# Reordering of the prologue timeline (adaLN products, weight folds, first projections and head transposes) with a new PSUM bank assignment for two adaLN products

A Trainium2 kernel in raw Bass, reviewed for correctness before it was run.

## The reference

~~~python
import numpy as np
import jax
import jax.numpy as jnp
def _softmax(x, axis=-1):
    return jax.nn.softmax(x, axis=axis)
def _gelu(x):
    return jax.nn.gelu(x, approximate=True)
def _silu(x):
    return jax.nn.silu(x)
def _sigmoid(x):
    return jax.nn.sigmoid(x)
def _layernorm(x, axis=-1, eps=1e-05):
    m = jnp.mean(x, axis=axis, keepdims=True)
    v = jnp.var(x, axis=axis, keepdims=True)
    return (x - m) / jnp.sqrt(v + eps)
def _scatter_add(tgt, idx, src, axis=0):
    return tgt.at[idx].add(src)
def _segment_sum(src, seg, n):
    return jax.ops.segment_sum(src, seg, n)
kernel_name = 'mk_cond_resid_d1_seqx_r4_689616'
def setup_inputs(seed: int=0):
    np.random.seed(seed)
    _w = jnp.asarray
    def _rec_inputs():
        import jax
        import jax.numpy as jnp
        _rk = jax.random.key(seed)
        x = -5.13e-06 + 0.01765 * jax.random.normal(jax.random.fold_in(_rk, 1), (2, 1024, 256), jnp.float32)
        _lenS = 1024 - jax.random.randint(jax.random.fold_in(_rk, 7), (2,), 0, max(1, 1024 // 4) + 1, jnp.int32)
        _lenS2 = 1024 - jax.random.randint(jax.random.fold_in(_rk, 8), (2,), 0, max(1, 1024 // 4) + 1, jnp.int32)
        cond_1024 = 0.0061147 + 1.02565 * jax.random.normal(jax.random.fold_in(_rk, 11), (2, 256), jnp.float32)
        return (x, cond_1024)
    x, cond_1024 = _rec_inputs()
    def _L0_cond_setup():
        import math
        import jax, jax.numpy as jnp
        import numpy as np
        EPS = 1e-07
        MAX_TANH_ARG = 1.0 - 1e-05
        def _norm(x):
            return jnp.sqrt(jnp.sum(x * x, axis=-1, keepdims=True)).clip(EPS)
        def logmap0(x):
            n = _norm(x)
            return jnp.arctanh(jnp.clip(n, EPS, MAX_TANH_ARG)) * x / n
        def expmap0(v):
            n = _norm(v)
            return jnp.tanh(n) * v / n
        def mobius_add(x, y):
            x2 = jnp.sum(x * x, -1, keepdims=True)
            y2 = jnp.sum(y * y, -1, keepdims=True)
            xy = jnp.sum(x * y, -1, keepdims=True)
            num = (1 + 2 * xy + y2) * x + (1 - x2) * y
            den = (1 + 2 * xy + x2 * y2).clip(EPS)
            return num / den
        def plin(x, w, b):
            return expmap0(logmap0(x) @ w + b)
        def layer_norm(x, eps=1e-06):
            m = x.mean(-1, keepdims=True)
            v = ((x - m) ** 2).mean(-1, keepdims=True)
            return (x - m) / jnp.sqrt(v + eps)
        def _beta(a, b):
            return math.exp(math.lgamma(a) + math.lgamma(b) - math.lgamma(a + b))
        D, H, FF = (256, 16, 1024)
        HD = D // H
        BETA_N = _beta(D / 2, 0.5)
        BETA_H = _beta(HD / 2, 0.5)
        def _to_heads(p):
            B, S, _ = p.shape
            t = logmap0(p).reshape(B, S, H, HD) * (BETA_H / BETA_N)
            return expmap0(jnp.transpose(t, (0, 2, 1, 3)))
        def _from_heads(ph):
            B, _, S, _ = ph.shape
            t = logmap0(ph) * (BETA_N / BETA_H)
            t = jnp.transpose(t, (0, 2, 1, 3)).reshape(B, S, D)
            return expmap0(t)
        key = jax.random.key(seed)
        ks = jax.random.split(key, 20)
        B, S = (4, 256)
        x = expmap0(0.02 * jax.random.normal(ks[0], (B, S, D), jnp.float32))
        t_emb = jax.random.normal(ks[1], (B, 1, D), jnp.float32)
        g = lambda k, sh: 0.02 * jax.random.normal(k, sh, jnp.float32)
        return {'x': x, 't_emb': t_emb, 'w_q': g(ks[2], (D, D)), 'b_q': jnp.zeros((D,), jnp.float32), 'w_k': g(ks[3], (D, D)), 'b_k': jnp.zeros((D,), jnp.float32), 'w_v': g(ks[4], (D, D)), 'b_v': jnp.zeros((D,), jnp.float32), 'w_o': g(ks[5], (D, D)), 'b_o': jnp.zeros((D,), jnp.float32), 'w_f1': g(ks[6], (D, FF)), 'b_f1': jnp.zeros((FF,), jnp.float32), 'w_f2': g(ks[7], (FF, D)), 'b_f2': jnp.zeros((D,), jnp.float32), 'w_ada': g(ks[8], (D, 6 * D)), 'b_ada': jnp.zeros((6 * D,), jnp.float32)}
    _L0_cond_all = _L0_cond_setup()
    _L0_cond_in = {k: v for k, v in _L0_cond_all.items() if k in ('w_q', 'b_q', 'w_k', 'b_k', 'w_v', 'b_v', 'w_o', 'b_o', 'w_f1', 'b_f1', 'w_f2', 'b_f2', 'w_ada', 'b_ada')}
    del _L0_cond_all
    return {'x': x, 'cond_1024': cond_1024, 'L0_cond_w_q': _L0_cond_in['w_q'], 'L0_cond_b_q': _L0_cond_in['b_q'], 'L0_cond_w_k': _L0_cond_in['w_k'], 'L0_cond_b_k': _L0_cond_in['b_k'], 'L0_cond_w_v': _L0_cond_in['w_v'], 'L0_cond_b_v': _L0_cond_in['b_v'], 'L0_cond_w_o': _L0_cond_in['w_o'], 'L0_cond_b_o': _L0_cond_in['b_o'], 'L0_cond_w_f1': _L0_cond_in['w_f1'], 'L0_cond_b_f1': _L0_cond_in['b_f1'], 'L0_cond_w_f2': _L0_cond_in['w_f2'], 'L0_cond_b_f2': _L0_cond_in['b_f2'], 'L0_cond_w_ada': _L0_cond_in['w_ada'], 'L0_cond_b_ada': _L0_cond_in['b_ada']}
def reference(x, cond_1024, L0_cond_w_q, L0_cond_b_q, L0_cond_w_k, L0_cond_b_k, L0_cond_w_v, L0_cond_b_v, L0_cond_w_o, L0_cond_b_o, L0_cond_w_f1, L0_cond_b_f1, L0_cond_w_f2, L0_cond_b_f2, L0_cond_w_ada, L0_cond_b_ada):
    import jax
    import jax.numpy as jnp
    def _L0_cond_ref(x, t_emb, w_q, b_q, w_k, b_k, w_v, b_v, w_o, b_o, w_f1, b_f1, w_f2, b_f2, w_ada, b_ada):
        import math
        import jax, jax.numpy as jnp
        import numpy as np
        EPS = 1e-07
        MAX_TANH_ARG = 1.0 - 1e-05
        def _norm(x):
            return jnp.sqrt(jnp.sum(x * x, axis=-1, keepdims=True)).clip(EPS)
        def logmap0(x):
            n = _norm(x)
            return jnp.arctanh(jnp.clip(n, EPS, MAX_TANH_ARG)) * x / n
        def expmap0(v):
            n = _norm(v)
            return jnp.tanh(n) * v / n
        def mobius_add(x, y):
            x2 = jnp.sum(x * x, -1, keepdims=True)
            y2 = jnp.sum(y * y, -1, keepdims=True)
            xy = jnp.sum(x * y, -1, keepdims=True)
            num = (1 + 2 * xy + y2) * x + (1 - x2) * y
            den = (1 + 2 * xy + x2 * y2).clip(EPS)
            return num / den
        def plin(x, w, b):
            return expmap0(logmap0(x) @ w + b)
        def layer_norm(x, eps=1e-06):
            m = x.mean(-1, keepdims=True)
            v = ((x - m) ** 2).mean(-1, keepdims=True)
            return (x - m) / jnp.sqrt(v + eps)
        def _beta(a, b):
            return math.exp(math.lgamma(a) + math.lgamma(b) - math.lgamma(a + b))
        D, H, FF = (256, 16, 1024)
        HD = D // H
        BETA_N = _beta(D / 2, 0.5)
        BETA_H = _beta(HD / 2, 0.5)
        def _to_heads(p):
            B, S, _ = p.shape
            t = logmap0(p).reshape(B, S, H, HD) * (BETA_H / BETA_N)
            return expmap0(jnp.transpose(t, (0, 2, 1, 3)))
        def _from_heads(ph):
            B, _, S, _ = ph.shape
            t = logmap0(ph) * (BETA_N / BETA_H)
            t = jnp.transpose(t, (0, 2, 1, 3)).reshape(B, S, D)
            return expmap0(t)
        ada = t_emb @ w_ada + b_ada
        sh_msa, sc_msa, g_msa, sh_mlp, sc_mlp, g_mlp = jnp.split(ada, 6, axis=-1)
        residual = x
        xn = layer_norm(logmap0(x))
        xm = expmap0(xn * (1 + sc_msa) + sh_msa)
        q = _to_heads(plin(xm, w_q, b_q))
        k = _to_heads(plin(xm, w_k, b_k))
        v = _to_heads(plin(xm, w_v, b_v))
        qt, kt, vt = (logmap0(q), logmap0(k), logmap0(v))
        scores = jnp.einsum('bhqd,bhkd->bhqk', qt, kt) / math.sqrt(HD)
        attn = jax.nn.softmax(scores, axis=-1)
        out_h = expmap0(jnp.einsum('bhqk,bhkd->bhqd', attn, vt))
        attn_out = plin(_from_heads(out_h), w_o, b_o)
        attn_t = g_msa * logmap0(attn_out)
        x = mobius_add(residual, expmap0(attn_t))
        residual = x
        xn = layer_norm(logmap0(x))
        xm = expmap0(xn * (1 + sc_mlp) + sh_mlp)
        ff = plin(plin(xm, w_f1, b_f1), w_f2, b_f2)
        ff_t = g_mlp * logmap0(ff)
        return mobius_add(residual, expmap0(ff_t))
    x = x + _L0_cond_ref(x, cond_1024[:, None, :], L0_cond_w_q, L0_cond_b_q, L0_cond_w_k, L0_cond_b_k, L0_cond_w_v, L0_cond_b_v, L0_cond_w_o, L0_cond_b_o, L0_cond_w_f1, L0_cond_b_f1, L0_cond_w_f2, L0_cond_b_f2, L0_cond_w_ada, L0_cond_b_ada)
    return x
_drawn_inputs = setup_inputs
def setup_inputs(seed=0):
    import zlib
    import numpy as np
    out = dict(_drawn_inputs(seed))
    spreads = {'L0_cond_b_q': (0.0, 0.8),
     'L0_cond_b_k': (0.0, 0.8),
     'L0_cond_b_v': (0.0, 0.1),
     'L0_cond_b_o': (0.0, 0.1),
     'L0_cond_b_f1': (0.0, 0.1),
     'L0_cond_b_f2': (0.0, 0.1),
     'L0_cond_b_ada': (0.0, 0.1)}
    factors = {'L0_cond_w_q': 8.0, 'L0_cond_w_k': 8.0}
    for name, (base, spread) in spreads.items():
        noise = np.random.default_rng([zlib.crc32(name.encode()), seed]).standard_normal(out[name].shape)
        drawn = base * np.exp(spread * noise) if base else spread * noise
        out[name] = jnp.asarray(drawn.astype(out[name].dtype))
    for name, factor in factors.items():
        out[name] = (out[name] * factor).astype(out[name].dtype)
    return out
~~~

## The kernel before

This version passed the check below.

Parts that the change does not touch are left out, as marked.

~~~python
import math
from contextlib import ExitStack
import numpy as np
import concourse.bass as bass
from concourse import mybir
F32 = mybir.dt.float32
F16 = mybir.dt.float16
I32 = mybir.dt.int32
ALU = mybir.AluOpType
ACT = mybir.ActivationFunctionType
AX_X = mybir.AxisListType.X
P = 128
B, S, D, H, FF = 2, 1024, 256, 16, 1024
HD = D // H
KD = D // P
KF = FF // P
TILES = B * S // P
TB = TILES // B
CH = 2
HG = 4
RING = 3
QW = 512
GROUPS = B * (S // QW) * (H // HG)
KT = S // P
KTU = 2
UNITS = GROUPS * KT * KTU
UT = QW // P
LAYER_UNITS = TILES // UT
EPS = 1e-7
EPS2 = EPS * EPS
MAX_TANH = float(np.float32(1.0 - 1e-5))
A = math.atanh(MAX_TANH)
def _beta(a, b):
    return math.exp(math.lgamma(a) + math.lgamma(b) - math.lgamma(a + b))
C = _beta(HD / 2, 0.5) / _beta(D / 2, 0.5)
assert C * C > H and A * A / math.sqrt(HD) < 60
SH1, SC1, G1, SH2, SC2, G2 = range(6)
def _atanh_series():
    w = (0.5 - 0.5 * np.cos(np.pi * (np.arange(2000) + 0.5) / 2000)) / 9
    fit = np.polynomial.chebyshev.Chebyshev.fit(w, np.arctanh(np.sqrt(w)) / np.sqrt(w), 4)
    return [float(c) for c in fit.convert(kind=np.polynomial.Polynomial).coef]
ATANH = _atanh_series()
def group(g):
    n = H // HG
    return g // (2 * n), g // n % 2, g % n
def key_tile_order():
    first = [(g, kt) for part in (range(0, 4), range(4, 6), range(6, KT)) for g in range(2) for kt in part]
    return first + [(g, kt) for g in range(2, GROUPS) for kt in range(KT)]
ORDER = key_tile_order()
LAST = [ORDER.index((g, KT - 1)) for g in range(GROUPS)]
STAGES = [(g, *part) for part in ((0, 4), (4, 6), (6, KT)) for g in range(2)] + \
    [(g, 0, KT) for g in range(2, GROUPS)]
def timeline():
    fill = {}
    def put(unit, *jobs):
        for job in jobs:
            fill.setdefault(int(unit), []).append(job)
    out = [("ada", 0), ("ada_add", 0)] + [("ada", i) for i in range(1, 6)] + [("x_rstd", 0), ("u_all", 0)]
    out += [("uT", 0), ("za", 0), ("zv", 0), ("zb", 0)] + [("ada_add", i) for i in range(1, 6)]
    out += [("split", 0), ("parts", 0)]
    out += [("foldT", i) for i in range(4)]
    out += [("uT", 1), ("za", 1), ("zv", 1), ("zb", 1), ("foldF", 0), ("qkT", 0), ("qkT", 1)]
    out += [("split", 1), ("parts", 1), ("foldF", 1), ("foldB", 0)]
    out += [("uT", 2), ("za", 2), ("zv", 2), ("zb", 2), ("qkT", 2), ("qkT", 3)]
    out += [("stage", 0), ("stage", 1), ("sums_zero", 0)]
    put(0, ("split", 2))
    put(4, ("parts", 2))
    put(6, ("uT", 3))
    put(7, ("za", 3))
    put(8, ("zv", 3))
    put(9, ("zb", 3))
    put(10, ("qkT", 4))
    put(11, ("qkT", 5), ("stage", 2), ("stage", 3))
    put(12, ("split", 3))
    put(14, ("parts", 3))
    put(21, ("qkT", 6))
    put(22, ("qkT", 7), ("stage", 4), ("stage", 5))
    put(23, ("x_stats", 1))
    put(25, ("x_norm", 1))
    put(29, ("x_rstd", 1))
    for c, n in zip(range(TB // CH, TILES // CH), PROJ_AT):
        for kind, later in PROJ_STEPS:
            put(n + later, (kind, c))
        put(n + QKT_STEPS[0], ("qkT", 2 * c))
        put(n + QKT_STEPS[1], ("qkT", 2 * c + 1))
    def layers(v, n, d):
        for kind, later in LAYER_STEPS:
            m = {"oT": 2, "y": 2, "u2T": 2, "ff": UT}.get(kind, 1)
            for i in range(m):
                put(n + (later + i * (2 if kind == "ff" else 1)) * d, (kind, m * v + i))
    for v, n in enumerate(LAYERS_AT):
        layers(v, n, LAYERS_PACE)
    layers(LAYER_UNITS - 1, UNITS + 8, 1)
    for n in range(UNITS):
        out.append(("exp", n))
        if n % KTU == KTU - 1 and n >= 2 * KTU - 1:
            out.append(("sums", n // KTU - 1))
        for g in range(GROUPS):
            if n == KTU * LAST[g] + 5:
                out.append(("acc", g))
            if n == KTU * LAST[g] + 8:
                out.append(("accT", g))
            if g >= 2 and n == KTU * LAST[g - 2] + 4:
                out.append(("stage", STAGES.index((g, 0, KT))))
        out += fill.pop(n, [])
    out += [("sums", UNITS // KTU - 1), ("acc", GROUPS - 1), ("accT", GROUPS - 1)]
    for n in sorted(fill):
        out += fill[n]
    return out
PROJ_AT = (31, 54, 77, 100)
PROJ_STEPS = (("u", 0), ("u_sq", 2), ("uT", 4), ("za", 6), ("zv", 8), ("zb", 9), ("split", 11), ("parts", 14))
QKT_STEPS = (20, 22)
LAYER_STEPS = (("oT", 0), ("y", 2), ("gy", 4), ("mid", 7), ("mid_tanh", 9), ("x1", 10), ("x1_norm", 14),
               ("x1_rstd", 18), ("u2", 21), ("u2_norm", 24), ("u2T", 24), ("ff", 26), ("end", 33), ("end_y", 36),
               ("end_norm", 39), ("end_tanh", 42))
LAYERS_AT = (74, 138, 202)
LAYERS_PACE = 1.2
TIMELINE = timeline()
SCORES, SUMS = 2, 6
def bank_of(kind, n):
    early = n < 2 if kind == "zb" else n < 4
    return {
        "ada": lambda: SUMS + 1 if n == 0 else SCORES + n - 1, "uT": lambda: 0, "za": lambda: 1, "zv": lambda: 0,
        "zb": lambda: SUMS + 1 if early else 1, "foldT": lambda: SUMS, "foldF": lambda: SUMS,
        "foldB": lambda: SUMS, "qT": lambda: SCORES + 2 * (n % 2) if early else 0,
        "kT": lambda: SCORES + 1 + 2 * (n % 2) if early else 1, "accT": lambda: n % 2,
        "oT": lambda: n % 2, "y": lambda: n % 2, "u2T": lambda: n % 2, "ff": lambda: n % 2,
    }[kind]()
TOKEN_STEPS = ("x_rstd", "u_all", "u_sq", "x1_rstd", "mid", "mid_tanh", "u2_norm", "end", "end_norm", "end_tanh")
def uses_of_banks():
    at, count = {}, [0] * 8
    for kind, n in TIMELINE:
        keys = {"qkT": ("kT", "qT")}.get(kind, (kind,))
        if kind in ("ada", "uT", "za", "zv", "zb", "foldT", "foldF", "foldB", "qkT", "accT", "oT", "y", "u2T", "ff"):
            for key in keys:
                bank = bank_of(key, n)
                at[key, n] = (bank, count[bank])
                count[bank] += 1
    return at, count
BANK_USE, BANK_USES = uses_of_banks()
def build(nc, x, cond_t, w_ada, b_ada, w_qkv, b_qkv, w_o, b_o, w_f1, b_f1, b_f1_cols, w_f2, b_f2, out):
    with ExitStack() as ctx:
        def sb(name, shape, dt=F32):
            return ctx.enter_context(nc.sbuf_tensor(name, shape, dt))
        def sem(name):
            return ctx.enter_context(nc.semaphore(name))
        x_sb = sb("x_sb", [P, TILES, D])
        qT = sb("qT", [P, B, H // 2, S], F16)
        kT = sb("kT", [P, B, H // 2, S], F16)
        kz = sb("kz", [P, 2, HG, S], F16)
        v1 = sb("v1", [P, TILES, H, HD + 1])
        probs = sb("probs", [P, RING, HG, QW])
        attn0 = sb("attn0", [P, TB, D])
        accT = sb("accT", [P, QW])
        wo_sb = sb("wo_sb", [P, KD, D])
        fg = sb("fg", [P, KD, 2 * D])
        fg_row = sb("fg_row", [P, 2 * D])
        wqkv_sb = sb("wqkv_sb", [P, KD, 3 * D])
        bqkv_sb = sb("bqkv_sb", [P, 3 * D])
        bo_sb = sb("bo_sb", [P, D])
        b2_sb = sb("b2_sb", [P, D])
        mods = sb("mods", [P, B, 6, D])
        identf = sb("identf", [P, P])
        ident = sb("ident", [P, P], F16)
        proj = sb("proj", [P, 4608])
        lay = sb("lay", [P, 2, UT, D])
        small = sb("small", [P, 696])
        u_two = proj[:, 0:512].rearrange("p (t d) -> p t d", t=CH)
        uT = proj[:, 512:1024].rearrange("p (t k m) -> p t k m", t=CH, k=KD)
        z = proj[:, 1024:2560].rearrange("p (t n) -> p t n", t=CH)
        sq = proj[:, 2560:4096].rearrange("p (t n) -> p t n", t=CH)
        q_parts = proj[:, 2560:3584].bitcast(F16).rearrange("p (h s e) -> p h s e", s=4, e=HD)
        k_parts = proj[:, 3584:4608].bitcast(F16).rearrange("p (h s e) -> p h s e", s=4, e=HD)
        q_used = qT[:].bitcast(F32)[:, 0, :, 0:D]
        y_sb, x1 = q_used[:, 0:UT], q_used[:, UT:2 * UT]
        u2 = lay[:, 0]
        tT = lay[:, 1].rearrange("p t (k m) -> p t k m", k=KD)
        gz = lay[:, 1]
        pr = probs[:].rearrange("p r h q -> p (r h q)")
        w2w1 = pr[:, 0:4096].rearrange("p (f n) -> p f n", f=KF)
        b1_sb = pr[:, 4096:4096 + FF]
        ada_sb = qT[:, 1].rearrange("p h s -> p (h s)").bitcast(F32)[:, 0:3072].rearrange("p (k n) -> p k n", k=KD)
        k_later = kT[:, 1].rearrange("p h s -> p (h s)").bitcast(F32)
        u_batch = k_later[:, 0:TB * D].rearrange("p (t d) -> p t d", d=D)
        bada_sb = k_later[:, TB * D:TB * D + 6 * D]
        w1_sb = attn0[:].rearrange("p t d -> p (t d)").rearrange("p (k n) -> p k n", k=KD)
        attn1 = kT[:, 0].rearrange("p h s -> p (h s)").bitcast(F32)[:, 0:TB * D].rearrange("p (t d) -> p t d", d=D)
        attn = [attn0[:], attn1]
        dump = mods[:, 0, SH1:SC1 + 1]
        def u_of(c):
            return u_batch[:, CH * c:CH * (c + 1)] if CH * c < TB else u_two
        at = [0]
        def cols(n):
            at[0] += n
            return small[:, at[0] - n:at[0]]
        stats = cols(2 * TILES).rearrange("p (t s) -> p t s", s=2)
        x_n2, x_rstd, b1_n2 = cols(TILES), cols(TILES), cols(1)
        cols(1)
        cond_sb = cols(KD * B).rearrange("p (k b) -> p k b", k=KD)
        b1c_sb = cols(KF)
        bn = cols(6 * TB).rearrange("p (t s) -> p t s", s=6)
        rowt = [cols(TB) for _ in range(11)]
        usq, ru, clip_t = cols(TB), cols(TB), cols(TB)
        W3 = CH * 3 * (H + 1)
        ss, rn, split_t = cols(W3), cols(W3), cols(W3)
        rden = cols(UT * HG).rearrange("p (t h) -> p t h", h=HG)
        s12, rs12, ts12 = cols(2 * UT), cols(2 * UT), cols(2 * UT)
        s1, s2, r_, r_s2 = s12[:, 0:UT], s12[:, UT:], rs12[:, 0:UT], rs12[:, UT:]
        s3, n_, al, y2, p_, a_, b_, t_, n2_1, rstd1, r2, usq2, d1, d2, r1 = (cols(UT) for _ in range(15))
        tanh_in, tanh_out, clip2_t = cols(UT), cols(UT), cols(UT)
        st1 = cols(2 * UT).rearrange("p (t s) -> p t s", s=2)
        wk_ps = ctx.enter_context(nc.psum_tensor("wk_ps", [P, 2, 512], F32))
        sc_ps = ctx.enter_context(nc.psum_tensor("sc_ps", [P, 2, 2, QW], F32))
        acc_ps = ctx.enter_context(nc.psum_tensor("acc_ps", [P, 2, QW], F32))
        banks = [wk_ps[:, 0], wk_ps[:, 1], sc_ps[:, 0, 0], sc_ps[:, 0, 1], sc_ps[:, 1, 0], sc_ps[:, 1, 1],
                 acc_ps[:, 0], acc_ps[:, 1]]
        ld_x = [sem(f"ld_x{i}") for i in range(4)]
        ld_cond, ld_bada = sem("ld_cond"), sem("ld_bada")
        ld_ada = [sem(f"ld_ada{i}") for i in range(3)]
        ld_qkv, ld_bqkv, ld_o, ld_bo = sem("ld_qkv"), sem("ld_bqkv"), sem("ld_o"), sem("ld_bo")
        ld_f1, ld_f2, ld_b1, ld_b1c, ld_b2 = sem("ld_f1"), sem("ld_f2"), sem("ld_b1"), sem("ld_b1c"), sem("ld_b2")
        consts = sem("consts")
        bank_full = [sem(f"bank{i}_full") for i in range(8)]
        bank_free = [sem(f"bank{i}_free") for i in range(8)]
        u_ready = sem("u_ready")
        usq_ready = sem("usq_ready")
        zsq_ready = sem("zsq_ready")
        parts_ready = sem("parts_ready")
        kz_ready = [sem(f"kz{i}_ready") for i in range(6)]
        values_ready = sem("values_ready")
        sums_zeroed = sem("sums_zeroed")
        scores_ready = sem("scores_ready")
        probs_ready = sem("probs_ready")
        sums_done = sem("sums_done")
        acc_ready = sem("acc_ready")
        gy_ready = sem("gy_ready")
        ysq_ready = sem("ysq_ready")
        u2_ready, u2sq_ready = sem("u2_ready"), sem("u2sq_ready")
        norm_ready, tanh_ready = sem("norm_ready"), sem("tanh_ready")
        out_ready, stored = sem("out_ready"), sem("stored")
        b1sq_ready = sem("b1sq_ready")
        logs_ready = sem("logs_ready")
        rstd_ready = sem("rstd_ready")
        ru_ready = sem("ru_ready")
        heads_ready = sem("heads_ready")
        dots_ready = sem("dots_ready")
        ab_ready = sem("ab_ready")
        r2_ready, r1_ready = sem("r2_ready"), sem("r1_ready")
        dve_chain, pool_chain, act_chain = sem("dve_chain"), sem("pool_chain"), sem("act_chain")
        block = ctx.enter_context(nc.Block())
        def full(eng, key, n):
            bank, use = BANK_USE[key, n]
            eng.wait_ge(bank_full[bank], use + 1)
            return banks[bank], bank_free[bank]
        def drained(eng, key, n):
            bank, use = BANK_USE[key, n]
            eng.wait_ge(bank_free[bank], use + 1)
        def kz_sem(stage):
            return kz_ready[stage if stage < 6 else STAGES[stage][0] % 2]
        def on_pool(kind, n):
            return (kind in ("x_rstd", "u_sq") and n > 0
                    or kind in TOKEN_STEPS and kind not in ("x_rstd", "u_all", "u_sq") and n < LAYER_UNITS - 1)
        def token_step(work, kind, n):
            eng, mark, link, ts, mul, add = work.eng, work.mark, work.link, work.ts, work.mul, work.add
            def mobius_norm():
                link(ts(s12, s12, EPS2, ALU.max))
                work.rsqrt(rs12, s12, ts12)
                mark(ts(r_, r_, A, ALU.mult, 1.0, ALU.min))
                link(mul(n_, s2, r_s2))
                mul(tanh_in, n_, r_).then_inc(norm_ready, 1)
            def mobius_factors(x2, tanhs):
                mark(ts(b_, x2, -1.0, ALU.mult, 1.0, ALU.add))
                mark(ts(p_, s3, 2.0, ALU.mult))
                eng.wait_ge(tanh_ready, tanhs)
                link(mul(al, tanh_out, r_s2))
                mark(mul(y2, al, al))
                mark(mul(p_, p_, al))
                link(mul(b_, b_, al))
                mark(mul(y2, y2, s2))
                link(ts(p_, p_, 1.0, ALU.add))
                mark(add(a_, p_, y2))
                link(mul(t_, x2, y2))
                link(add(t_, t_, p_))
                ts(t_, t_, EPS, ALU.max).then_inc(ab_ready, 1)
            if kind in ("x_rstd", "x1_rstd"):
                eng.wait_ge(logs_ready, n + 1 if kind == "x_rstd" else B + n + 1)
                st, rstd = ((stats[:, TB * n:TB * (n + 1)], x_rstd[:, TB * n:TB * (n + 1)]) if kind == "x_rstd"
                            else (st1, rstd1))
                w = st.shape[1]
                t2, s = rowt[1][:, 0:w], rowt[3][:, 0:w]
                t1, t0 = rowt[0][:, 0:w], rowt[2][:, 0:w]
                link(mul(s, s, t2))
                link(mul(t1, s, s))
                link(mul(t1, t1, st[:, :, 1]))
                link(ts(t1, t1, 1e-6, ALU.add))
                work.rsqrt(t2, t1, t0)
                mul(rstd, s, t2).then_inc(rstd_ready, 1)
            elif kind in ("u_all", "u_sq"):
                w = TB if kind == "u_all" else CH
                eng.wait_ge(usq_ready, TB if kind == "u_all" else CH * (n + 1))
                if kind == "u_sq":
                    drained(eng, "zb", n - 1)
                work.clip(ru[:, 0:w], usq[:, 0:w], clip_t[:, 0:w]).then_inc(ru_ready, 1)
            elif kind == "mid":
                eng.wait_ge(ysq_ready, 2 * n + 1)
                mobius_norm()
            elif kind == "mid_tanh":
                eng.wait_ge(dots_ready, 3 * n + 1)
                mobius_factors(x_n2[:, UT * n:UT * (n + 1)], 2 * n + 1)
            elif kind == "u2_norm":
                eng.wait_ge(u2sq_ready, n + 1)
                work.clip(r2, usq2, clip2_t).then_inc(r2_ready, 1)
            elif kind == "end":
                eng.wait_ge(r2_ready, n + 1)
                eng.wait_ge(dots_ready, 3 * n + 2)
                drained(eng, "ff", UT * n + UT - 1)
                mark(mul(d2, d2, r2))
                link(mul(clip2_t, r2, r2))
                mark(mul(d1, d1, clip2_t))
                link(ts(d2, d2, 2.0, ALU.mult))
                link(add(d1, d1, d2))
                if n == 0:
                    eng.wait_ge(b1sq_ready, 1)
# ... lines 324 to 365 left out
        def _(pool):
# ... lines 367 to 377 left out
            for kind, n in TIMELINE:
                if on_pool(kind, n):
                    token_step(work, kind, n)
                elif kind == "parts":
                    pool.wait_ge(heads_ready, n + 1)
                    f = ss[:, 0:CH * 3 * H].rearrange("p (t h) -> p t h", t=CH)
# ... lines 384 to 390 left out
        def _(act):
# ... lines 392 to 408 left out
            for kind, n in TIMELINE:
                if kind == "u_all":
                    for t in range(TB):
                        act.wait_ge(u_ready, t + 1)
                        square(u_batch[:, t], lay[:, t // UT, t % UT], usq[:, t:t + 1]).then_inc(usq_ready, 1)
                elif kind == "u_sq":
                    act.wait_ge(u_ready, CH * (n + 1))
                    for t in range(CH):
                        square(u_two[:, t], sq[:, 0, D * t:D * (t + 1)], usq[:, t:t + 1]).then_inc(usq_ready, 1)
                elif kind == "uT" and CH * n < TB:
                    copy(uT.rearrange("p t k m -> p (t k m)"), kind, n)
                elif kind == "foldT":
                    copy(w2w1[:, 2 * n:2 * n + 2, D:2 * D], kind, n)
                elif kind == "foldF":
                    copy(fg[:, n], kind, n)
                elif kind == "foldB":
                    copy(fg_row[:], kind, n)
                    act.wait_ge(ld_b1, 16)
                    square(b1_sb, b1_sb, b1_n2).then_inc(b1sq_ready, 1)
                elif kind == "split":
                    for t in range(CH):
                        drained(act, ("zv", "zb")[t], n)
                        act.activation(sq[:, t], z[:, t], ACT.Square).then_inc(zsq_ready, 1)
                elif kind == "qkT" and n < TB:
                    copy(kT[:, 0, :, P * n:P * (n + 1)], "kT", n)
                    copy(qT[:, 0, :, P * n:P * (n + 1)], "qT", n)
# ... lines 435 to 470 left out
        def _(pe):
# ... lines 472 to 487 left out
            for kind, n in TIMELINE:
                if kind == "ada":
                    if n == 0:
                        pe.wait_ge(ld_cond, 16)
                    if n < 3:
                        pe.wait_ge(ld_ada[n], 16)
                    bank, filled = take(kind, n)
                    product(bank, lambda k: cond_sb[:, k, n // 3:n // 3 + 1].to_broadcast([P, P]),
                            lambda k: ada_sb[:, k, 512 * (n % 3):512 * (n % 3 + 1)]).then_inc(filled, 1)
                elif kind == "foldT":
                    if n == 0:
                        pe.wait_ge(ld_f1, 16)
# ... lines 500 to 504 left out
                    mm.then_inc(filled, 1)
                elif kind in ("foldF", "foldB"):
                    bank, filled = take(kind, n)
                    if n == 0:
                        pe.wait_ge(ld_f2, 16)
                        pe.wait_ge(ld_b1c, 16)
                    for f in range(KF):
                        lhs = (w2w1[:, f, D + P * n:D + P * (n + 1)] if kind == "foldF"
                               else b1c_sb[:, f:f + 1].to_broadcast([P, P]))
                        mm = pe.matmul(bank, lhs, w2w1[:, f], start=(f == 0), stop=(f == KF - 1))
                    mm.then_inc(filled, 1)
                elif kind == "uT":
                    bank, filled = take(kind, n)
                    pe.wait_ge(u_ready, CH * (n + 1))
                    if n == 0:
                        pe.wait_ge(consts, 4)
                    turn(bank, [u_of(n)[:, t] for t in range(CH)]).then_inc(filled, 1)
                elif kind == "za":
                    if n == 0:
                        pe.wait_ge(ld_qkv, 16)
                    drained(pe, "uT", n)
                    bank, filled = take("za", n)
                    product(bank, lambda k: uT[:, 0, k], lambda k: wqkv_sb[:, k, 0:2 * D]).then_inc(filled, 1)
                elif kind == "zv":
                    bank, filled = take("zv", n)
                    for t in range(CH):
                        mm = product(bank[:, D * t:D * (t + 1)], lambda k: uT[:, t, k],
                                     lambda k: wqkv_sb[:, k, 2 * D:3 * D])
                    mm.then_inc(filled, 1)
                elif kind == "zb":
                    bank, filled = take("zb", n)
                    product(bank, lambda k: uT[:, 1, k], lambda k: wqkv_sb[:, k, 0:2 * D]).then_inc(filled, 1)
                elif kind == "qkT":
                    pe.wait_ge(parts_ready, n // CH + 1)
                    for parts, key in ((k_parts, "kT"), (q_parts, "qT")):
                        bank, filled = take(key, n)
                        for h in range(H // 2):
                            h0 = H * (n % CH) + 2 * h
                            mm = pe.transpose(bank.bitcast(F16)[:, P * h:P * (h + 1)],
                                              parts[:, h0:h0 + 2].rearrange("p h s e -> p (h s e)"), ident[:])
                        mm.then_inc(filled, 1)
                elif kind == "exp":
                    g, kt = ORDER[n // KTU]
                    b, qh, hg = group(g)
                    if n == 0:
                        for i in range(SCORES, SUMS):
                            pe.wait_ge(bank_free[i], BANK_USES[i])
                    for i, (sg, t0, _) in enumerate(STAGES):
                        if n % KTU == 0 and (g, kt) == (sg, t0):
                            pe.wait_ge(kz_sem(i), 32 * (g // 2 + 1) if g >= 2 else 32)
                    if n >= 2:
                        pe.wait_ge(probs_ready, n - 1)
# ... lines 557 to 585 left out
                elif kind == "y":
# ... lines 587 to 590 left out
                    for t in range(2):
                        mm = product(bank[:, D * t:D * (t + 1)], lambda k: tT[:, 2 * (n % 2) + t, k],
                                     lambda k: wo_sb[:, k])
                    mm.then_inc(filled, 1)
                elif kind == "u2T":
# ... lines 596 to 598 left out
                elif kind == "ff":
                    if n == 0:
                        drained(pe, "foldB", 0)
                    drained(pe, "u2T", n // 2)
                    bank, filled = take(kind, n)
                    product(bank, lambda k: tT[:, n % UT, k], lambda k: fg[:, k]).then_inc(filled, 1)
        @block.vector
        def _(dve):
# ... lines 607 to 659 left out
            def modulate(o, rows, st, rstd, scale, shift, w, u_sem, each):
                first = []
                for t in range(w + 1):
                    if t < w:
                        first.append(mark(stt(o(t), rows(t), st(t), scale, ALU.subtract, ALU.mult)))
                    if t:
                        after(first[t - 1])
                        row = stt(o(t - 1), o(t - 1), rstd(t - 1), shift, ALU.mult, ALU.add)
                        if each or t == w:
                            row.then_inc(u_sem, 1)
                        else:
                            mark(row)
            def mobius_ab(uses):
# ... lines 673 to 683 left out
            for kind, n in TIMELINE:
                if kind in TOKEN_STEPS and not on_pool(kind, n) and kind not in ("u_all", "end_tanh"):
                    token_step(work, kind, n)
                if kind == "ada_add":
                    bank, freed = full(dve, "ada", n)
                    tt(mods[:, n // 3, 2 * (n % 3):2 * (n % 3) + 2].rearrange("p m d -> p (m d)"), bank,
                       bada_sb[:, 512 * (n % 3):512 * (n % 3 + 1)], ALU.add).then_inc(freed, 1)
# ... lines 691 to 694 left out
                elif kind == "x_norm":
                    row_norm(stats[:, TB * n:TB * (n + 1)], x_n2[:, TB * n:TB * (n + 1)], TB)
                elif kind in ("u_all", "u"):
                    w, dst = (TB, u_batch) if kind == "u_all" else (CH, u_two)
                    t0 = 0 if kind == "u_all" else CH * n
                    b = t0 // TB
                    if kind == "u_all":
                        drained(dve, "ada", 0)
                    if n in (0, TB // CH):
                        dve.wait_ge(rstd_ready, b + 1)
                    modulate(lambda t: dst[:, t], lambda t: x_sb[:, t0 + t], lambda t: stats[:, t0 + t, 0:1],
                             lambda t: x_rstd[:, t0 + t:t0 + t + 1], mods[:, b, SC1], mods[:, b, SH1], w,
                             u_ready, True)
                    if kind == "u_all":
                        token_step(work, kind, n)
                elif kind == "uT" and CH * n >= TB:
                    bank, freed = full(dve, kind, n)
                    dve.tensor_copy(uT.rearrange("p t k m -> p (t k m)"), bank).then_inc(freed, 1)
                elif kind in ("za", "zv", "zb"):
                    if n == 0:
                        dve.wait_ge(ld_bqkv, 16)
                    t0 = CH * n if CH * n < TB else 0
                    bank, freed = full(dve, kind, n)
                    if kind == "za":
                        if n:
                            dve.wait_ge(values_ready, n)
                        dve.wait_ge(ru_ready, max(1, n - TB // CH + 2))
                        stt(z[:, 0, 0:2 * D], bank, ru[:, t0:t0 + 1], bqkv_sb[:, 0:2 * D],
                            ALU.mult, ALU.add).then_inc(freed, 1)
                    elif kind == "zv":
                        mark(stt(z[:, 0, 2 * D:], bank[:, 0:D], ru[:, t0:t0 + 1], bqkv_sb[:, 2 * D:],
                                 ALU.mult, ALU.add))
                        stt(z[:, 1, 2 * D:], bank[:, D:2 * D], ru[:, t0 + 1:t0 + 2], bqkv_sb[:, 2 * D:],
                            ALU.mult, ALU.add).then_inc(freed, 1)
                    else:
                        stt(z[:, 1, 0:2 * D], bank, ru[:, t0 + 1:t0 + 2], bqkv_sb[:, 0:2 * D],
                            ALU.mult, ALU.add).then_inc(freed, 1)
                elif kind == "split":
                    if n:
                        dve.wait_ge(values_ready, n)
# ... lines 735 to 743 left out
                    stt(ss[:, 0:nh].rearrange("p (s h) -> p s h", h=H),
                        rn[:, 0:nh].rearrange("p (s h) -> p s h", h=H), A,
                        rn[:, nh:].unsqueeze(2).to_broadcast([P, CH * 3, H]), ALU.mult, ALU.min
                        ).then_inc(heads_ready, 1)
                elif kind == "parts":
                    dve.wait_ge(heads_ready, n + 1)
                    f = ss[:, 0:CH * 3 * H].rearrange("p (t h) -> p t h", t=CH)
# ... lines 751 to 755 left out
                    for t in range(CH):
                        after(qk[t])
                        for s, parts in ((0, q_parts), (1, k_parts)):
                            his.append(mark(dve.tensor_copy(
                                parts[:, H * t:H * (t + 1), 0],
                                z[:, t, D * s:D * (s + 1)].rearrange("p (h e) -> p h e", e=HD))))
                    los = []
                    for t in range(CH):
                        for s, parts, lo in ((0, q_parts, 2), (1, k_parts, 1)):
                            after(his[2 * t + s])
                            los.append(mark(tt(parts[:, H * t:H * (t + 1), lo],
                                               z[:, t, D * s:D * (s + 1)].rearrange("p (h e) -> p h e", e=HD),
                                               parts[:, H * t:H * (t + 1), 0], ALU.subtract)))
                    mark(dve.tensor_copy(q_parts[:, :, 1], q_parts[:, :, 0]))
                    after(los[-1])
                    mark(dve.tensor_copy(q_parts[:, :, 3], q_parts[:, :, 2]))
                    dve.tensor_copy(k_parts[:, :, 2:4], k_parts[:, :, 0:2]).then_inc(parts_ready, 1)
                elif kind == "qkT" and n >= TB:
                    for key, dst in (("kT", kT), ("qT", qT)):
                        bank, freed = full(dve, key, n)
                        dve.tensor_copy(dst[:, 1, :, P * (n - TB):P * (n - TB + 1)],
                                        bank.bitcast(F16).rearrange("p (h m) -> p h m", m=P)).then_inc(freed, 1)
                elif kind == "sums_zero":
                    for i in range(SUMS, 8):
                        dve.wait_ge(bank_free[i], BANK_USES[i])
                    dve.memset(acc_ps[:], 0.0).then_inc(sums_zeroed, 1)
# ... lines 782 to 804 left out
                elif kind == "gy":
# ... lines 806 to 808 left out
                    dve.wait_ge(gy_ready, 2 * n + 1)
                    dots(lambda t: x1[:, t], lambda t: x_sb[:, UT * n + t], s3, 3 * n + 1)
                elif kind == "x1":
                    mobius_ab(2 * n + 1)
# ... lines 813 to 820 left out
                elif kind == "u2":
# ... lines 822 to 824 left out
                    dve.wait_ge(rstd_ready, B + n + 1)
                    modulate(lambda t: u2[:, t], lambda t: x1[:, t], lambda t: st1[:, t, 0:1],
                             lambda t: rstd1[:, t:t + 1], mods[:, b, SC2], mods[:, b, SH2], UT,
                             u2_ready, False)
                    dve.wait_ge(u2_ready, n + 1)
                    dots(lambda t: u2[:, t], lambda t: fg_row[:, D:2 * D], d2, 3 * n + 2)
                elif kind == "ff":
                    bank, freed = full(dve, kind, n)
# ... lines 833 to 840 left out
                elif kind == "end_y":
# ... lines 842 to 853 left out
                    dve.wait_ge(gy_ready, 2 * n + 2)
                    dots(lambda t: gz[:, t], lambda t: x1[:, t], s3, 3 * n + 3)
                elif kind == "end_tanh":
                    if not on_pool(kind, n):
# ... lines 858 to 867 left out
class Work:
# ... lines 869 to 890 left out
    def rsqrt(self, y, a, t):
        self.link(self.ts(y.bitcast(I32), a.bitcast(I32), -0.5, ALU.mult, float(0x5F3759DF), ALU.add))
        for _ in range(3):
            self.link(self.mul(t, y, y))
            if self.pool:
                self.link(self.mul(t, t, a))
                self.link(self.ts(t, t, -0.5, ALU.mult, 1.5, ALU.add))
                self.link(self.mul(y, y, t))
            else:
                self.link(self.stt(t, t, -0.5, a, ALU.mult, ALU.mult))
                self.link(self.stt(y, t, 1.5, y, ALU.add, ALU.mult))
# ... lines 902 to 905 left out
def kernel(x, cond_1024, L0_cond_w_q, L0_cond_b_q, L0_cond_w_k, L0_cond_b_k, L0_cond_w_v, L0_cond_b_v,
# ... lines 907 to 927 left out
    ap = {k: nc.dram_tensor(k, a.shape, mybir.dt.from_np(a.dtype), kind="ExternalInput").ap()
          for k, a in arrays.items()}
    out = nc.dram_tensor("out_x", (P, TILES, D), F32, kind="ExternalOutput").ap()
# ... lines 931 to 936 left out
~~~

## The change

The change shortens the prologue before the first exp unit by interleaving independent work more tightly. The weight-fold transposes move up behind the first projection. The last adaLN product is delayed, and its add on the Vector engine goes between `split` 0 and `parts` 0. The second chunk's projection and split are issued before the first chunk's head transposes, and `foldF`/`foldB` fill later gaps. `ada` 0 moves to bank 6 and `ada` 5 to bank 7, so that `zb` 0 does not wait for an adaLN drain and `foldT` follows a bank freed early.

~~~diff
--- before.py
+++ after.py
@@ -54,15 +54,14 @@
     fill = {}
     def put(unit, *jobs):
         for job in jobs:
             fill.setdefault(int(unit), []).append(job)
-    out = [("ada", 0), ("ada_add", 0)] + [("ada", i) for i in range(1, 6)] + [("x_rstd", 0), ("u_all", 0)]
-    out += [("uT", 0), ("za", 0), ("zv", 0), ("zb", 0)] + [("ada_add", i) for i in range(1, 6)]
-    out += [("split", 0), ("parts", 0)]
-    out += [("foldT", i) for i in range(4)]
-    out += [("uT", 1), ("za", 1), ("zv", 1), ("zb", 1), ("foldF", 0), ("qkT", 0), ("qkT", 1)]
-    out += [("split", 1), ("parts", 1), ("foldF", 1), ("foldB", 0)]
-    out += [("uT", 2), ("za", 2), ("zv", 2), ("zb", 2), ("qkT", 2), ("qkT", 3)]
+    out = [("ada", 0), ("ada_add", 0)] + [("ada", i) for i in range(1, 5)] + [("x_rstd", 0), ("u_all", 0)]
+    out += [("uT", 0), ("za", 0), ("zv", 0), ("zb", 0)] + [("foldT", i) for i in range(4)] + [("ada", 5)]
+    out += [("ada_add", i) for i in range(1, 5)]
+    out += [("uT", 1), ("split", 0), ("ada_add", 5), ("parts", 0), ("za", 1), ("zv", 1), ("zb", 1), ("split", 1)]
+    out += [("qkT", 0), ("qkT", 1), ("foldF", 0), ("uT", 2), ("parts", 1), ("za", 2), ("zv", 2), ("zb", 2)]
+    out += [("foldF", 1), ("qkT", 2), ("qkT", 3), ("foldB", 0)]
     out += [("stage", 0), ("stage", 1), ("sums_zero", 0)]
     put(0, ("split", 2))
     put(4, ("parts", 2))
     put(6, ("uT", 3))
@@ -119,9 +118,9 @@
 SCORES, SUMS = 2, 6
 def bank_of(kind, n):
     early = n < 2 if kind == "zb" else n < 4
     return {
-        "ada": lambda: SUMS + 1 if n == 0 else SCORES + n - 1, "uT": lambda: 0, "za": lambda: 1, "zv": lambda: 0,
+        "ada": lambda: {0: SUMS, 5: SUMS + 1}.get(n, SCORES + n - 1), "uT": lambda: 0, "za": lambda: 1, "zv": lambda: 0,
         "zb": lambda: SUMS + 1 if early else 1, "foldT": lambda: SUMS, "foldF": lambda: SUMS,
         "foldB": lambda: SUMS, "qT": lambda: SCORES + 2 * (n % 2) if early else 0,
         "kT": lambda: SCORES + 1 + 2 * (n % 2) if early else 1, "accT": lambda: n % 2,
         "oT": lambda: n % 2, "y": lambda: n % 2, "u2T": lambda: n % 2, "ff": lambda: n % 2,
~~~

## The check

The check is the build for the chip, then a run in the instruction-level simulator with its race detector on. The run must end, and the outputs must be finite and agree with the reference within bounds. The ways it can end:

A. it passes
B. a data race: two accesses to the same memory (SBUF, PSUM or DRAM) that nothing orders, a PSUM bank conflict among them
C. a semaphore race: a wait that different increments can meet, or an increment or clear that is not ordered with a wait and can change what the wait sees
D. deadlock or hang: instructions wait on each other for ever, whether the build finds the cycle, the simulator stops, or the run times out
E. NaN or inf turns up in an output or on the way
F. wrong values: finite, but they differ from the reference by more than the check allows
G. a read of memory that was never written or still holds another tile's data, or an access out of bounds
H. the build refuses the kernel: no space, an operand or instruction that the hardware rules do not allow, or a check of the builder such as low-precision accumulation
I. the chip stops the program with an error

## The review, before the run

Every engine walks the same `TIMELINE`, so a reorder changes two things: the per-bank use sequence, and the implicit ordering that engine program order gave to aliased SBUF.

**PSUM banks, counted.** All uses are numbered from `TIMELINE`.
- Bank 6 is now `ada` 0, `foldT` 0–3, `foldF` 0, `foldF` 1, `foldB`: 8 uses, as before.
- Bank 7 is `zb` 0, `ada` 5, `zb` 1: 3 uses, as before.
- Banks 2–5 hold `ada` 1–4 and then two early `qT`/`kT` uses each.
- Banks 0 and 1 keep their sequences.
- `sums_zero` and the first `exp` wait for `BANK_USES`, which still match.

**Deadlock.**
- PE `ada` 5 needs `zb` 0 drained, and DVE does that before `ada_add` 1.
- PE `zb` 1 needs `ada_add` 5, which on DVE follows `split` 0. That needs ACT `split` 0, which follows the `uT` 1 copy, and PE issues `uT` 1 before `zb` 1.
- ACT `split` 1 needs `zv` 1 and `zb` 1 drained. PE issues both before `qkT` 0, and DVE reaches them after `parts` 0 and `values_ready` 1.
- PE `zb` 2 (bank 1) needs `za` 2 drained, which follows DVE `parts` 1. ACT `uT` 2 follows `foldF` 0, in the same order as on PE. No cycle was found.

**Folds.** `foldT` waits for `ld_f1`, and `foldF` for `ld_f2` and `ld_b1c`. ACT copies `foldB` before its first exp overwrites the `probs` ring that holds `w2w1`. Safe.

**adaLN.** `ada_sb` lies in `qT[:, 1]` and `bada_sb` in `kT[:, 1]`. Both are overwritten only by `qkT` 8 and later. `u_all` needs only `ada` 0. Safe.

**The `proj` scratch, the place that deserves the least trust.** Two views share columns:
- `sq = proj[:, 2560:4096]`, so `sq[:, 0]` is columns 2560–3327 and `sq[:, 1]` is 3328–4095.
- `q_parts = proj[:, 2560:3584]` and `k_parts = proj[:, 3584:4608]`.

ACT writes `sq` in `split` n. DVE writes the parts in `parts` n. PE reads the parts in `qkT` 2n and 2n+1.

Chunk 1's squares may therefore be written only after PE has transposed chunk 0's parts. No semaphore states this directly. In the old timeline ACT met `qkT` 0 and `qkT` 1 before `split` 1. Its copies waited for the filled `kT`/`qT` banks, so ACT's program order protected the reads. Every later chunk still follows that pattern: `split` 2 comes after `qkT` 2–3, and `split` 3 after `qkT` 4–5.

The new list has `("zb", 1), ("split", 1)` and then `("qkT", 0), ("qkT", 1)`. ACT now meets `split` 1 first. Its only waits are `drained(act, ("zv", "zb")[t], n)`. Those prove that DVE drained `zv` 1 and `zb` 1, hence that PE finished those two products. PE runs `qkT` 0 after `zb` 1, so nothing shows that the transposes have run.

PE in turn waits only for `parts_ready` 1 and the freed banks. `values_ready` comes from Pool after `heads_ready` and says nothing about PE.

So ACT's write of `sq[:, 0]` (2560–3327) is unordered with PE reads of `q_parts` for both tiles (2560–3071 and 3072–3583). `sq[:, 1]` is unordered with the tail of tile 1's q and with tile 0's k (3584–4095).

DVE `parts` 1 rewrites all of `q_parts` and `k_parts`. It is ordered after ACT `split` 1 but likewise not after `qkT` 0/1.

In time PE may often win, because DVE must drain `za` 1 and `zv` 1 first. That is luck, not an edge. If PE loses, squares read as fp16 parts would spoil q and k of the first two tiles.

**Numerics, dtypes and shapes.** No operand changes except the bank index, so no build objection is expected.

Chances: A 5%, B 87%, C 2%, D 2%, E 1%, F 2%, G 1%, H 0%, I 0%.

Forecast: B.

## The result

The version failed with a data race.

~~~text
RaceCondition: Single-core race (core 0)
WRITE(proj) without proper synchronization with prior op READ(proj) which is PE instruction #61, but this WRITE is only synchronized with PE instructions through #50.
Prior Instruction I-2071 :  PE Matmult wait:S[bank2_free]>=1 out=[dt.float16@sc_ps_set:[[4096, 128], [1, 128]]] in=[dt.float16@ident_set:[[128, 128], [1, 128]], dt.float16@proj_set+5120:[[9216, 128], [1, 128]]] start_tensor_calc=True stop_tensor_calc=True is_transpose=True tile_size=(128, 128) tile_position=(0, 0) 
Current Instruction I-1138 : ACT Activation wait:S[bank0_free]>=4 out=[dt.float32@proj_set+2560:[[4608, 128], [1, 768]]] in=[dt.float32@proj_set+1024:[[4608, 128], [1, 768]], 0, 1, 0] func=ActivationFunctionType.Square  update:S[zsq_ready]++1
~~~

## The repair

A later version passed the same check. Against the failing version:

~~~diff
--- before.py
+++ after.py
@@ -419,18 +419,20 @@
                 elif kind == "foldT":
                     copy(w2w1[:, 2 * n:2 * n + 2, D:2 * D], kind, n)
                 elif kind == "foldF":
                     copy(fg[:, n], kind, n)
                 elif kind == "foldB":
                     copy(fg_row[:], kind, n)
                     act.wait_ge(ld_b1, 16)
                     square(b1_sb, b1_sb, b1_n2).then_inc(b1sq_ready, 1)
                 elif kind == "split":
+                    if n:
+                        full(act, "qT", CH * n - 1)
                     for t in range(CH):
                         drained(act, ("zv", "zb")[t], n)
                         act.activation(sq[:, t], z[:, t], ACT.Square).then_inc(zsq_ready, 1)
                 elif kind == "qkT" and n < TB:
                     copy(kT[:, 0, :, P * n:P * (n + 1)], "kT", n)
                     copy(qT[:, 0, :, P * n:P * (n + 1)], "qT", n)
                 elif kind == "exp":
                     kt = n // KTU
                     act.wait_ge(scores_ready, n + 1)
~~~

## Why

**The fault.** Two views of `proj` share columns. `sq = proj[:, 2560:4096]` is written by ACT in `split`. `q_parts = proj[:, 2560:3584]` and `k_parts = proj[:, 3584:4608]` are read by PE in `qkT`. Chunk 1's squares may be written only after PE has transposed chunk 0's parts.

No semaphore in `split` says so: it waits only on `drained(act, ("zv", "zb")[t], n)`. Before the change, the list held `("qkT", 0), ("qkT", 1)` and then `("split", 1)`. ACT copies the early `kT` and `qT` banks, so it had to wait for PE's last transpose before it reached `split` 1. The change puts `("zb", 1), ("split", 1)` ahead of `("qkT", 0), ("qkT", 1)`. ACT now meets `split` 1 first, and that implied order is gone.

**The message, counted out.** Bank 0 is used by `uT` 0, `zv` 0, `uT` 1, `zv` 1, so `bank0_free` >= 4 is `drained(act, "zv", 1)`. The writer is therefore `split` 1 with t = 0. It reads `z[:, 0]` at 1024 and writes `sq[:, 0]`, columns 2560–3327.

The reader takes fp16 offset 5120, which is fp32 column 2560: heads 0 and 1 of tile 0 in `q_parts`. It waits for `bank2_free` >= 1, which is the release of `ada` 1 before `qT` 0. So it is the first transpose of `qT` 0.

The PE numbers agree. Take two matmuls per `product`, and four transposes per `uT` and per `foldT`; these bodies are partly left out. `ada` 0–4 end at 10, `uT` 0 at 14, `za`/`zv`/`zb` 0 at 22, `foldT` at 38, `ada` 5 at 40, `uT` 1 at 44, `za` 1 at 46, `zv` 1 at 50. Then `zb` 1 ends at 52 and `kT` 0 at 60, so the first `qT` 0 transpose is 61. ACT knows of PE work through `zv` 1 and no further, as the message states.

**The repair.** Only two lines differ: `if n:` and `full(act, "qT", CH * n - 1)`. For n = 1 this waits for `qT` 1, the second use of bank 4 after `ada` 3, hence `bank_full[4]` >= 2. PE issues tile 0 before tile 1, and `kT` before `qT`, so that increment covers all the transposes of chunk 0.

This cures the fault: it is the missing edge itself. DVE's `parts` 1 also overwrites those columns. It runs after DVE's own `split` 1, whose wait for ACT's squares would be in left-out lines. Given such a wait it inherits the edge, and the passing run agrees.

The new wait closes no cycle. PE reaches `qT` 1 through loads, `consts`, `u_ready`, `parts_ready`, banks freed by DVE, and banks freed by ACT's `foldT` and `uT` copies, which ACT meets before `split` 1; none of these needs ACT's `split` 1. For later chunks the order already held, so there the wait adds nothing new.

The repair leaves the reordered timeline and the bank change as they were. The bank change, `{0: SUMS, 5: SUMS + 1}`, has nothing to do with the race.

**Not settled.** The checker reported this one pair. Whether it would also have named `sq[:, 1]` or `parts` 1 is not run, and neither is whether the values came out wrong.

## On a chip

It can do harm on a chip: the Trainium skill's architecture overview ("Trainium Architecture — The Big Picture") says engines run in parallel and synchronize only through semaphores, and the code puts none between these two accesses. If ACT writes first, PE transposes fp32 squares read as fp16 parts, which spoils q or k. How often timing would let that happen is not run.

## The review in hindsight

The review named both the cause and the letter. The deciding step was to list the columns of `sq`, `q_parts` and `k_parts`, and then ask what ordered ACT's `split` 1 after PE's `qkT` 0 and 1. It found that the old order rested on ACT's own copies, and that "Its only waits are `drained(act, ("zv", "zb")[t], n)`".

Three statements beside that step are looser.
- "Every later chunk still follows that pattern" holds for chunks 2 to 4. From `qkT` 8 on, DVE does the copies (`kind == "qkT" and n >= TB`). Chunks 5 to 7 are therefore ordered through DVE's program order and the `zv`/`zb` drains, which is a different chain.
- "squares read as fp16 parts would spoil q and k of the first two tiles" reaches too far. Tile 1's k lies in columns 4096–4607, beyond the end of `sq`; only `parts` 1 could overwrite it.
- "In time PE may often win" was not worked out. After `parts` 0, DVE has the wait on `values_ready` at `za` 1 and three operations (`za` 1 and two for `zv` 1) before ACT may start. PE must issue 32 transposes to finish `qkT` 0 and 1.

None of these touches the verdict.

## What to carry to other kernels

When a list that every engine walks is reordered, look for buffers that are views of one scratch area, and ask for each overwrite which wait proves that the last reader is done. If the answer is that the engine met an earlier job first, the order lives in the list and moves with it. Count the wait that remains back to the last instruction it proves on the reading engine; when a different engine does the overwrite, a reader beyond that instruction, with no other wait, drain or barrier that covers it, is a race. One cure is a wait for the last reader's own completion, placed before the overwrite.
